# A change to a kernel

A Trainium2 kernel in raw Bass. Each change is traced through the code before it is run; then its result is given, and at the end why.

## The inputs

From the reference program:

~~~python
kernel_name = 'mk_decoder_preln_d1_seqx_r8_2435d9'
~~~

The reference program's inputs, by name, type and shape:

~~~text
x: float32 [1, 1024, 128]
ctx_1024: float32 [1, 6404, 128]
mask_BxSxS2_ik0: int32 [1, 1024, 6404]
L0_attn_W_q: float32 [128, 128]
L0_attn_W_k: float32 [128, 128]
L0_attn_W_v: float32 [128, 128]
L0_attn_W_o: float32 [128, 128]
L0_attn_W_down_kv: float32 [128, 32]
L0_attn_W_up_k: float32 [32, 128]
L0_attn_W_up_v: float32 [32, 128]
L0_xattn_W: float32 [128, 128]
L0_xattn_b: float32 [128]
L0_ffn_w_gate: float32 [352, 128]
L0_ffn_w_up: float32 [352, 128]
L0_ffn_w_down: float32 [128, 352]
~~~

## The kernel

This version passes the check below. Parts that the changes do not touch are left out, as marked.

~~~python
from contextlib import ExitStack
import numpy as np
import concourse.bass as bass
from concourse import mybir
ALU = mybir.AluOpType
ACT = mybir.ActivationFunctionType
AX = mybir.AxisListType
F32 = mybir.dt.float32
BF16 = mybir.dt.bfloat16
I32 = mybir.dt.int32
F32R = mybir.dt.float32r
P = 128
BANK = 512
HEADS = 16
LAMBDA_DECAY = 0.01
NEG = -1000000.0
LN_EPS = 1e-5
BLOCK = 16
PARTS = 3
SLOTS = 5
PART_ROWS = 72
MATH_ROWS = 112
SHIFT_ROW = 112
FULL_ROWS = SHIFT_ROW + PARTS
HG = 4
VW = 32
def decoder_layer(nc, x, ctx, mask, w_q, w_k, w_v, w_o, w_down_kv, w_up_k, w_up_v,
                  xw, xb, w_gate, w_up, w_down, out):
    S, D = x.shape[1], x.shape[2]
    S2 = ctx.shape[1]
    DL = w_down_kv.shape[1]
    FF = w_gate.shape[0]
    HD = D // HEADS
    NT = S // P
    NG = HEADS // HG
    NH = S // BANK
    TPB = BANK // P
    NK = -(-S2 // P)
    NKF = S2 // P
    KREM = S2 - NKF * P
    NC = -(-S2 // BANK)
    MP = 2 * BANK
    NMP = -(-S2 // MP)
    NF = -(-FF // P)
    SCALE = float(D) ** -0.5
    MID_TOKEN = S // 2
    ROUNDER = 1.5 * 2.0 ** 22
    TIE_DOWN = 1.0 - 2.0 ** -22
    NKW = FF // P
    assert FF > NKW * P
    assert D == P and HD == 8 and KREM > 0
    UNITS = HG * TPB
    BLKS = NH * NT
    PAIRS = NG * BLKS // 2
    PU = 2 * HG + 1
    MAX_LEAD = 7
    MEM_UNIT = 8
    MEM_LAG = 2
    EARLY_PAIR = PAIRS - 3
    WARM_UP = 28
    KEEP_WARM = 4
    LEAD = 7
    with ExitStack() as stack:
        def sb(name, shape, dt=F32):
            return stack.enter_context(nc.sbuf_tensor(name, shape, dt))
        def sem(name):
            return stack.enter_context(nc.semaphore(name))
        PS = stack.enter_context(nc.psum_tensor("banks", [P, 8, BANK], F32))
        k_scratch = nc.dram_tensor("key_parts", [2, SLOTS, HD, HEADS, S], BF16, kind="Internal").ap()
        q_scratch = nc.dram_tensor("query_parts", [2, NH, PARTS, HD, HEADS, BANK], BF16, kind="Internal").ap()
        ident = sb("ident", [P, P])
        wq_sb = sb("wq_sb", [P, D]); wo_sb = sb("wo_sb", [P, D])
        xw_sb = sb("xw_sb", [P, D]); xwT = sb("xwT", [P, D]); xb_sb = sb("xb_sb", [P, 1])
        half_neg = sb("half_neg", [P, NT])
# ... lines 75 to 87 left out
        EXP_W = 2 * BANK
        NE = -(-S2 // EXP_W)
        esum = sb("esum", [P, NT, NE]); rden = sb("rden", [P, NT])
        with ExitStack() as first_stack:
            def sb0(name, shape, dt=F32):
                return first_stack.enter_context(nc.sbuf_tensor(name, shape, dt))
            xT = sb0("xT", [P, S])
            iota_i = sb0("iota_i", [P, S], I32); iota_d = sb0("iota_d", [P, 2 * S - P], I32)
            sb0("pad_first", [P, NK * P - 4 * S + P])
            parts_sb = sb0("operand_parts", [P, 4, PARTS, S], BF16)
        memT_lo = sb("memT_lo", [P, NK * P], F32R)
        memT_hi = sb("memT_hi", [P, NK * P], F32R)
# ... lines 100 to 103 left out
        NB = 2
        with ExitStack() as self_stack:
            def sb1(name, shape, dt=F32):
                return self_stack.enter_context(nc.sbuf_tensor(name, shape, dt))
# ... lines 108 to 110 left out
            v_ext = sb1("v_ext", [P, NT, HEADS, VW])
            decay = sb1("decay", [P, 2 * S - P])
        OPB = 4 * HG * S // 2
        logits_0 = sb("logits_0", [P, S2])
        pT = sb("pT", [P, 3, BANK]); sb("pad_0", [P, OPB - S2 - 3 * BANK])
        mem = sb("mem", [P, NK, D])
        fa = sb("fa", [P, 4, FF]); sb("pad_1", [P, OPB - NK * D - 4 * FF])
        logits_1 = sb("logits_1", [P, S2])
        fb = sb("fb", [P, 4, FF]); sb("pad_2", [P, (2 * HG + 2 + NG * NH) * BANK - S2 - 4 * FF])
        NRING = 4
# ... lines 121 to 123 left out
        def operand(buf, which):
            return ops[buf][:, which, :, :]
        QL, KL, QU, KU = range(4)
        SPLIT_ORDER = (KL, QL, QU, KU)
        turn_of = SPLIT_ORDER.index
        def queries(buf, which, half):
            return ops[buf][:, which, :, :].rearrange("p h n -> p (h n)").rearrange(
                "p (a h n) -> p a h n", a=NH, h=HG)[:, half, :, :]
        def mask_room(n, w):
            return mask_0[:, 0:w] if n == 0 else mring[:, (n - 1) % NRING, 0:w]
        def early_turn(k):
            return (None, 1, 2, 4, -1, 5, -1, 6)[k] if 0 <= k < 8 else -1
        def logits_sb(t):
            return (logits_0, logits_1)[t % 2]
        def ffn_weights():
            both = wg_raw[:, :, :].rearrange("p (a n) d -> p a (n d)", a=2)
            return ((both[:, 0, :], NF * D // BLOCK), (both[:, 1, :], NF * D // BLOCK), (wd_raw[:, :], FF // BLOCK))
        def weight_room(i):
            nb = ffn_weights()[i][1]
            small = turnT[:, :, :].rearrange("p a n -> p (a n)").rearrange("p (w a n) -> p w a n", w=4, a=2)
            return [small[:, i, 0, 0:nb], small[:, i, 1, 0:nb]] + [
                a[:, 0:nb * BLOCK] for a in (wguT[:, :, :].rearrange("p a n -> p (a n)"),
                                             wdT[:, :, :].rearrange("p j n -> p (j n)"),
                                             hT[:, :, :].rearrange("p j n -> p (j n)"))]
        wk_sb, wv_sb, wdn_sb = decay[:, 0:D], decay[:, D:2 * D], decay[:, 2 * D:2 * D + DL]
        wuk_sb, wuv_sb = decay[0:DL, 3 * D:4 * D], decay[0:DL, 4 * D:5 * D]
        ident_n = qc_hi[:, 1, :]
        zero_rows, one_rows = oT[0:MATH_ROWS - PART_ROWS, 0, :].bitcast(BF16), oT[0:PARTS, 1, :].bitcast(BF16)
        flat = lambda a: a.rearrange("p a b -> p (a b)")
        e_minus, e_plus = flat(probs[:, 0:2, :]), flat(probs[:, 2:4, :])
        scaled = [probs[:, 4, :], probs[:, 5, :]]
        wq_dh, wuk_dh = probs[:, 6, 0:D], probs[0:DL, 6, D:2 * D]
        wkvT, wdnT = probs[:, 6, 2 * D:3 * D], probs[0:DL, 6, 3 * D:4 * D]
        w_lift, w_rec = probs[:, 7, 0:2 * D], probs[:, 7, 2 * D:4 * D]
        s_x = sem("x_loaded"); s_w = sem("weights_loaded"); s_wk = sem("kv_weights_loaded"); s_mem = sem("mem_loaded"); s_fw = sem("ffn_loaded")
        s_ident = sem("ident_ready"); s_iota = sem("iota_ready"); s_iota2 = sem("iota_clamped")
        s_tab = sem("tables_ready"); s_one = [sem(f"ones_loaded_{b}") for b in range(NB)]; s_pool = sem("pool_chain"); s_const = sem("constant_rows_ready"); s_idc = sem("identity_copy_ready")
        s_var = sem("variance_ready"); s_rstd = sem("rstd_ready"); s_xn = sem("xn_ready")
        s_wsum = sem("kv_weights_summed"); s_wl = sem("weights_laid_out")
        s_wp = sem("weight_product_psum"); s_wc = sem("weight_product_taken")
# ... lines 164 to 168 left out
        s_mt = sem("memT_psum_ready"); s_mtc = sem("memT_psum_taken")
# ... lines 170 to 173 left out
        s_st = sem("scoresT_ready"); s_p = sem("probs_ready"); s_sel = sem("diag_selected")
# ... lines 175 to 185 left out
        s_fwq = sem("ffn_weight_quantized"); s_fsc = sem("ffn_weight_scales_ready"); s_fwt = sem("ffn_weightT_psum"); s_fwc = sem("ffn_weightT_taken")
# ... lines 187 to 191 left out
        def unit(b, i):
            half, pair, odd = b // NT, b % NT // 2, b % 2
            head = i // 2 + 2 * ((i + odd) % 2)
            on = i % 2 == 0
            return head, (half if on else 1 - half) * TPB + pair, half
        def max_slot(mu):
            return (mu + max(mu - 1, 0) // UNITS) % 2
        def rows_slot(hg):
            return (hg + 1) % 2
        def attn_turn(t, c):
            first = NC - LEAD + 1
            return (t + 3, c - first) if c >= first else (t + 2, c + NC - first)
        def chunk(c):
            return c * BANK, min(BANK, S2 - c * BANK)
        def tiles_of(c):
            return [(k, min(P, S2 - k * P)) for k in range(c * TPB, min((c + 1) * TPB, NK))]
        ROW_BANKS = (4, 5, 7)
        EARLY_AFTER = (2, 4, 7, 8)
        def logits_bank(n):
            return n % 4 if n < NC else n % 2
        def store(sp, t):
            sp.wait_ge(s_f12, t + 1)
            sp.dma_start(out[0, t * P:(t + 1) * P, :], x_sb[:, t, :]).then_inc(s_out, 16)
        @block.sync
        def _(sp):
            sp.dma_start(x_sb[:, :, :], x[0].rearrange("(t p) d -> p t d", p=P)).then_inc(s_x, 16)
            for dst, src in ((wq_sb, w_q), (xw_sb, xw), (wo_sb, w_o)):
                sp.dma_start(dst[:, :], src).then_inc(s_w, 16)
            sp.dma_start(xb_sb[:, :], xb.rearrange("(p a) -> p a", a=1)).then_inc(s_w, 16)
            def store_parts(w):
                if w in (KL, KU):
                    for part, ready in ((0, s_hi), (1, s_mid), (2, s_lo)):
                        sp.wait_ge(ready, NH * (turn_of(w) + 1))
                        for slot in range(part, SLOTS, PARTS):
                            sp.dma_start(k_scratch[w // 2, slot].rearrange("d h n -> (d h) n"),
                                         parts_sb[:, w, part, :]).then_inc(s_scr[w], 16)
                    return
                sp.wait_ge(s_lo, NH * (turn_of(w) + 1))
                for half in range(NH):
                    sp.dma_start(q_scratch[w // 2, half].rearrange("a d h n -> (d h) a n"),
                                 parts_sb[:, w, :, half * BANK:(half + 1) * BANK]).then_inc(s_scr[w], 16)
            def load_constants(b):
                for w in range(4):
                    sp.dma_start(ops[b][PART_ROWS:MATH_ROWS, w, :, :],
                                 zero_rows.unsqueeze(1).broadcast_to([MATH_ROWS - PART_ROWS, HG, S])).then_inc(s_one[b], 16)
                for w in (KL, KU):
                    sp.dma_start(ops[b][SHIFT_ROW:FULL_ROWS, w, :, :],
                                 one_rows.unsqueeze(1).broadcast_to([PARTS, HG, S])).then_inc(s_one[b], 16)
            def load_operand(g, w):
                if g == 0:
                    sp.wait_ge(s_scr[w], 16 * (SLOTS if w in (KL, KU) else NH))
                for s in range(PARTS):
                    rows = operand(g % NB, w)[s * PARTS * HD:(s + 1) * PARTS * HD, :, :]
                    if w in (KL, KU):
                        src = k_scratch[w // 2, s:s + PARTS, :, g * HG:(g + 1) * HG].rearrange("a d h n -> (a d) h n")
                    else:
                        rows = rows.rearrange("p h n -> p (h n)").rearrange("p (a m) -> p a m", a=NH)
                        src = q_scratch[w // 2, :, :, :, g * HG:(g + 1) * HG].rearrange("f a d h n -> (a d) f (h n)")
                    sp.dma_start(rows, src).then_inc(s_op[w // 2][g % NB], 16)
            def load_mem():
                sp.dma_start(mem[:, 0:NKF, :], ctx[0, 0:NKF * P].rearrange("(t p) d -> p t d", p=P)).then_inc(s_mem, 16)
                sp.dma_start(mem[0:KREM, NKF, :], ctx[0, NKF * P:S2]).then_inc(s_mem, 16)
            def load_shift(hg):
                g, half = hg // NH, hg % NH
                sp.wait_ge(s_sp, hg + 1)
                for w in (QL, QU):
                    for i in range(PARTS):
                        row = queries(g % NB, w, half)[SHIFT_ROW + i:SHIFT_ROW + i + 1, :, :]
                        sp.dma_start(row.rearrange("p h (t q) -> p (h t) q", q=P),
                                     shift_parts[:, i, :]).then_inc(s_sh[hg % 2], 16)
            sp.wait_ge(s_const, 1)
            load_constants(0)
            store_parts(KL)
            store_parts(QL)
            load_operand(0, KL)
            load_operand(0, QL)
            load_mem()
            store_parts(QU)
            store_parts(KU)
            load_operand(0, QU)
            load_operand(0, KU)
            sp.wait_ge(s_mt, NC)
            load_constants(1)
            load_operand(1, KL)
            load_operand(1, QL)
            load_shift(0)
# ... lines 278 to 281 left out
            for hg in range(3, NG * NH):
                if hg % NH == 1 and hg // NH + 1 < NG:
                    g = hg // NH + 1
                    sp.wait_ge(s_st, (g - 1) * PU * BLKS // 2)
                    for w in (KL, QL, QU, KU):
                        load_operand(g, w)
                load_shift(hg)
            sp.wait_ge(s_mxd, NG * NH * UNITS)
            sp.dma_start(mask_room(0, MP), mask[0, 0:P, 0:MP]).then_inc(s_mk0, 16)
            sp.wait_ge(s_st, PAIRS * PU)
            load_mem()
            for t in range(NT + 1):
                for m in range(NMP if t < NT else 0):
                    n = t * NMP + m
                    if n == 0:
                        continue
                    if n == 1:
                        sp.wait_ge(s_pu, PAIRS)
                    if n > NRING:
                        sp.wait_ge(s_mu, n - NRING + 1)
# ... lines 302 to 310 left out
        def _(pool):
            chain = [0]
            def link(ins):
                chain[0] += 1
                ins.then_inc(s_pool, 1)
                pool.wait_ge(s_pool, chain[0])
            link(pool.memset(ident[:, :], 1.0))
            pool.affine_select(out=ident[:, :], in_=ident[:, :], compare_op=ALU.is_equal, fill=0.0, base=0,
                               pattern=[[-1, P]], channel_multiplier=1).then_inc(s_ident, 1)
            pool.wait_ge(s_ident, 1)
            link(pool.memset(half_neg[:, :], -0.5))
            pool.iota(iota_i[:, 0:S], pattern=[[1, S]], base=-MID_TOKEN, channel_multiplier=0).then_inc(s_iota, 1)
            pool.wait_ge(s_iota, 1)
            link(pool.memset(v_ext[:, :, :, :], 0.0))
            pool.memset(v_ext[:, :, :, HD:HD + 1], 1.0).then_inc(s_vclear, 1)
            pool.wait_ge(s_vclear, 1)
            pool.wait_ge(s_var, 1)
            pool.tensor_tensor(rstd[:, :], mv[:, :, 1], half_neg[:, :], ALU.pow).then_inc(s_rstd, 1)
            pool.wait_ge(s_rstd, 1)
            pool.wait_ge(s_xn, NH)
            pool.iota(iota_d[:, :], pattern=[[-1, 2 * S - P]], base=S - P, channel_multiplier=1).then_inc(s_iota, 1)
            pool.wait_ge(s_iota, 2)
            link(pool.memset(wg_raw[FF - NKW * P:P, :, :].rearrange("p (a n) d -> p a n d", a=2)[:, :, NKW, :], 0.0))
            pool.dma_start(wd_raw[:, :], w_down).then_inc(s_fw, 16)
            for i, w in enumerate((w_gate, w_up)):
                full = FF // P
                pool.dma_start(wg_raw[:, i * NF:i * NF + full, :],
                               w[0:full * P].rearrange("(t p) d -> p t d", p=P)).then_inc(s_fw, 16)
                pool.dma_start(wg_raw[0:FF - full * P, i * NF + full, :], w[full * P:FF]).then_inc(s_fw, 16)
            for i, (x, nb) in enumerate(ffn_weights()):
                sc, inv, v, pw, s2 = weight_room(i)
                wide = lambda a: a.unsqueeze(2).broadcast_to([P, nb, BLOCK])
                b3 = lambda a: a.rearrange("p (b k) -> p b k", k=BLOCK)
                pool.wait_ge(s_fsc, i + 1)
                link(pool.tensor_tensor(b3(v), b3(x), wide(inv), ALU.mult))
                link(pool.tensor_tensor(pw, v, v, ALU.mult))
                link(pool.tensor_scalar(s2, pw, 16.0, 2.0, ALU.is_ge, ALU.mult))
                link(pool.tensor_scalar(pw, pw, 4.0, 1.0, ALU.is_ge, ALU.add))
                link(pool.tensor_tensor(pw, pw, s2, ALU.add))
                link(pool.tensor_scalar(pw, pw, ROUNDER, 0.0, ALU.mult, ALU.add))
                link(pool.tensor_tensor(v, v, pw, ALU.add))
                link(pool.tensor_tensor(v, v, pw, ALU.subtract))
                pool.tensor_tensor(b3(x), b3(v), wide(sc), ALU.mult).then_inc(s_fwq, 1)
                pool.wait_ge(s_fwq, i + 1)
            def rstd_of(t, ready, done):
                pool.wait_ge(ready, t + 1)
                pool.tensor_tensor(rstd[:, t:t + 1], mv[:, t, 1:2], half_neg[:, t:t + 1], ALU.pow).then_inc(done, 1)
                pool.wait_ge(done, t + 1)
            for n in range(PAIRS):
                d0 = 2 * n % NT // 2 * P
                for j in (0, 2, 4, 6):
                    diag = probs[:, j, d0:d0 + P]
                    pool.wait_ge(s_p, n * PU + j + 1)
                    pool.affine_select(out=diag, in_=diag, compare_op=ALU.is_ge, fill=0.0, base=0,
                                       pattern=[[1, P]], channel_multiplier=-1).then_inc(s_sel, 1)
                pool.wait_ge(s_p, (n + 1) * PU)
                upper = probs[:, 2 * HG + n % 2, :].rearrange("p (h q) -> p h q", h=HG)
                pool.affine_select(out=upper, in_=upper, compare_op=ALU.is_ge, fill=0.0, base=-1,
                                   pattern=[[0, HG], [-1, P]], channel_multiplier=1).then_inc(s_sel, 1)
                if n == EARLY_PAIR:
                    rstd_of(0, s_o6, s_o7)
            def mask_piece(n):
                w = min(MP, S2 - (n % NMP) * MP)
                if n == 0:
                    pool.wait_ge(s_mk0, 16)
                else:
                    pool.wait_ge(s_mk[(n - 1) % NRING], 16 * ((n - 1) // NRING + 1))
                src = mask_room(n, w)
                pool.tensor_scalar(src.bitcast(F32), src, -1.0, -NEG, ALU.add, ALU.mult).then_inc(s_ma, 1)
                pool.wait_ge(s_ma, n + 1)
            for n in range(NMP + 1 + LEAD // 2):
# ... lines 382 to 398 left out
        def _(act):
# ... lines 400 to 421 left out
            def high_and_middle(w):
                for half in range(NH):
                    cols = slice(half * BANK, (half + 1) * BANK)
                    act.wait_ge(s_scaled, NH * turn_of(w) + half + 1)
                    act.activation(parts_sb[:, w, 0, cols], scaled[half], ACT.Copy).then_inc(s_hi, 1)
                for half in range(NH):
                    cols = slice(half * BANK, (half + 1) * BANK)
                    act.wait_ge(s_rem, NH * turn_of(w) + half + 1)
                    act.activation(parts_sb[:, w, 1, cols], scaled[half], ACT.Copy).then_inc(s_mid, 1)
# ... lines 431 to 444 left out
            def mem_high(c):
                k0, kw = chunk(c)
                act.wait_ge(s_mt, c + 1)
                if c == 0:
                    for w in range(4):
                        act.wait_ge(s_scr[w], 16 * (SLOTS if w in (KL, KU) else NH))
                act.activation(memT_hi[:, k0:k0 + kw], PS[:, c % 4, 0:kw], ACT.Copy).then_inc(s_mhi, 1)
            def mem_low(c):
                k0, kw = chunk(c)
                act.wait_ge(s_mls, c + 1)
                act.activation(memT_lo[:, k0:k0 + kw], PS[:, c % 4, 0:kw], ACT.Copy).then_inc(s_mlo, 1)
            for step in range(NC + MEM_LAG):
                if step < NC:
                    mem_high(step)
                if step >= MEM_LAG:
                    mem_low(step - MEM_LAG)
            def take_oT(half):
                act.wait_ge(s_pu, NT // 2 * (half + 1))
                if half == 0:
                    act.wait_ge(s_one[1], 96)
                act.activation(oT[:, half, :], PS[:, 3, :], ACT.Copy).then_inc(s_ot, 1)
            def attn_step(t, c):
                if c == 1:
                    if t == 0:
                        act.wait_ge(s_fwq, 3)
                    act.wait_ge(s_o3, t + 1)
                    act.activation(turnT[:, 0, :], PS[:, 6, 0:P], ACT.Copy).then_inc(s_o4, 1)
                if c == 5:
                    act.wait_ge(s_o9, t + 1)
                    act.activation(turnT[:, 1, :], PS[:, 6, 2 * P:3 * P], ACT.Copy).then_inc(s_o10, 1)
                if c == 6:
                    act.wait_ge(s_q1, t + 1)
                    if t >= 2:
                        act.wait_ge(s_lg, NC * (t - 1))
                    act.activation(qc[:, t % 2, :], PS[:, 6, 3 * P:4 * P], ACT.Identity,
                                   bias=xb_sb[:, 0:1]).then_inc(s_qb, 1)
                    act.wait_ge(s_qb, t + 1)
                    act.activation(qc_hi[:, t % 2, :], qc[:, t % 2, :], ACT.Copy).then_inc(s_q2, 1)
# ... lines 483 to 497 left out
            def exp_piece(t, e):
                act.wait_ge(s_nm, t + 1)
                w = min(EXP_W, S2 - e * EXP_W)
                y = logits_sb(t)[:, e * EXP_W:e * EXP_W + w]
                act.activation(y, y, ACT.Exp, bias=neg_max[:, t:t + 1],
                               accum_out=esum[:, t, e:e + 1]).then_inc(s_e, 1)
            def take_pT(t, c):
                n = t * NC + c
                act.wait_ge(s_pt, n + 1)
                if n >= 3:
                    act.wait_ge(s_ov, n - 2)
                full = [k for k, kw in tiles_of(c) if kw == P]
                o = len(full) * P
                last = act.activation(pT[:, n % 3, 0:o], PS[:, 2 + n % 2, 0:o], ACT.Copy)
                if len(full) < len(tiles_of(c)):
                    last = act.activation(pT[0:KREM, n % 3, o:o + P], PS[0:KREM, 2 + n % 2, o:o + P], ACT.Copy)
                last.then_inc(s_pc, 1)
            def ffn_weight(n):
                act.wait_ge(s_fwt, n + 1)
                if n < 2 * NF:
                    i, j = n // NF, n % NF
                    w = min(P, FF - j * P)
                    act.activation(wguT[:, i, j * P:j * P + w], PS[:, 7, 0:w], ACT.Copy).then_inc(s_fwc, 1)
                else:
                    for j in range(NF):
                        w = min(P, FF - j * P)
                        last = act.activation(wdT[0:w, j, :], PS[0:w, 7, j * P:(j + 1) * P], ACT.Copy)
                    last.then_inc(s_fwc, 1)
# ... lines 526 to 559 left out
        def _(dve):
            chain = [0]
            def link(ins):
                chain[0] += 1
                ins.then_inc(dch, 1)
                dve.wait_ge(dch, chain[0])
            def moments(t, src):
                link(dve.bn_stats(stats[:, t, :], src))
                link(dve.bn_aggr(mv[:, t, :], stats[:, t, :]))
            dve.memset(one_rows, 1.0)
            dve.memset(zero_rows, 0.0).then_inc(s_const, 1)
            dve.wait_ge(s_x, 16)
            for t in range(NT):
                dve.bn_stats(stats[:, t, :], x_sb[:, t, :])
# ... lines 574 to 576 left out
            link(last)
            dve.tensor_scalar(mv[:, :, 1], mv[:, :, 1], LN_EPS, None, ALU.add).then_inc(s_var, 1)
            dve.wait_ge(s_wk, 16 * 5)
            dve.tensor_tensor(wk_sb[:, :], wk_sb[:, :], wv_sb[:, :], ALU.add).then_inc(s_wsum, 1)
            dve.wait_ge(s_rstd, 1)
            for t in range(NT):
                last = dve.tensor_scalar(xn[:, t, :], x_sb[:, t, :], mv[:, t, 0:1], rstd[:, t:t + 1],
# ... lines 584 to 586 left out
            def scale_operand(w, half):
                b, scale = (2, SCALE) if w in (QL, QU) else (0, 1.0)
                e = e_minus if w in (QL, KU) else e_plus
                dve.wait_ge(s_kq, half + 1 + (NH if w in (QL, QU) else 0))
                if turn_of(w) > 0:
                    dve.wait_ge(s_lo, NH * turn_of(w) + half - 1)
                dve.scalar_tensor_tensor(scaled[half], PS[:, b + half, :], scale, e[:, half * BANK:(half + 1) * BANK],
                                         ALU.mult, ALU.mult).then_inc(s_scaled, 1)
# ... lines 595 to 609 left out
            def max_unit(mu):
                qt = (mu // UNITS) % NH * TPB + mu % TPB
                dve.wait_ge(s_mx, mu + 1)
                off = S - P - qt * P
                rows = PS[:, 4 + 2 * max_slot(mu):6 + 2 * max_slot(mu), :].rearrange("p a b -> p (a b)")
                dve.tensor_tensor_reduce(out=rows, in0=rows,
                                         in1=decay[:, off:off + S], scale=1.0, scalar=-3.0e38,
                                         op0=ALU.mult, op1=ALU.max,
                                         accum_out=row_max[:, mu:mu + 1]).then_inc(s_mxd, 1)
            def weight_scales(i):
                x, nb = ffn_weights()[i]
                sc, inv = weight_room(i)[0:2]
                dve.wait_ge(s_fw, 80)
                link(dve.tensor_reduce(sc, x.rearrange("p (b k) -> p b k", k=BLOCK), axis=AX.X, op=ALU.max,
                                       apply_absolute_value=True))
                link(dve.tensor_scalar(sc, sc, 1.0 / 6.0, 1e-12, ALU.mult, ALU.max))
                link(dve.reciprocal(inv, sc))
                dve.tensor_scalar(inv, inv, TIE_DOWN, None, ALU.mult).then_inc(s_fsc, 1)
            def shift_split(g):
                dve.wait_ge(s_mT, g + 1)
                src = PS[0:UNITS, 4 + 2 * rows_slot(g), 0:P]
                if g >= 1:
                    dve.wait_ge(s_sh[(g - 1) % 2], 16 * 2 * PARTS * ((g - 1) // 2 + 1))
                link(dve.tensor_scalar(shift_parts[:, 0, :], src, -1.0, None, ALU.mult))
                link(dve.scalar_tensor_tensor(shift_r[:, 0, :], src, -1.0, shift_parts[:, 0, :], ALU.mult, ALU.subtract))
                link(dve.tensor_copy(shift_parts[:, 1, :], shift_r[:, 0, :]))
                dve.tensor_tensor(shift_parts[:, 2, :], shift_r[:, 0, :], shift_parts[:, 1, :], ALU.subtract).then_inc(s_sp, 1)
            for i in range(3):
                weight_scales(i)
            dve.wait_ge(s_tab, 3)
            def attn_rows(t):
                dve.wait_ge(s_o1, t + 1)
                rows = PS[:, ROW_BANKS[t % 3], :].rearrange("p (h v) -> p h v", v=VW)
                link(dve.reciprocal(head_rcp[:, :], rows[:, :, HD]))
                dve.tensor_tensor(xn[:, t, :].rearrange("p (h d) -> p h d", d=HD), rows[:, :, 0:HD],
                                  head_rcp[:, :].unsqueeze(2).broadcast_to([P, HEADS, HD]), ALU.mult).then_inc(s_o2, 1)
                dve.wait_ge(s_o2, t + 1)
            def attn_step(t, c):
                if c == 2:
                    dve.wait_ge(s_o5, t + 1)
                    link(dve.tensor_tensor(x_sb[:, t, :], x_sb[:, t, :], PS[:, 6, P:2 * P], ALU.add))
                    moments(t, x_sb[:, t, :])
                    dve.tensor_scalar(mv[:, t, 1:2], mv[:, t, 1:2], LN_EPS, None, ALU.add).then_inc(s_o6, 1)
                if c == 4:
                    dve.wait_ge(s_o7, t + 1)
                    dve.tensor_scalar(xn[:, t, :], x_sb[:, t, :], mv[:, t, 0:1], rstd[:, t:t + 1],
                                      ALU.subtract, ALU.mult).then_inc(s_o8, 1)
                if c == 7:
                    dve.wait_ge(s_q2, t + 1)
                    dve.tensor_tensor(qc_lo[:, t % 2, :], qc[:, t % 2, :], qc_hi[:, t % 2, :].bitcast(F32),
                                      ALU.subtract).then_inc(s_ql, 1)
            def max_turn(mu):
                if mu >= UNITS and mu % UNITS == 1 and mu < NG * NH * UNITS + UNITS:
                    shift_split(mu // UNITS - 1)
                if mu < NG * NH * UNITS:
                    max_unit(mu)
            for mu in range(NG * NH * UNITS + 2):
                max_turn(mu)
            for k in range(8):
                step = early_turn(k)
                if step is None:
# ... lines 671 to 673 left out
            def masked(n):
# ... lines 675 to 681 left out
                elif n == 0:
                    dve.wait_ge(s_st, PAIRS * PU)
                elif n == NC:
                    dve.wait_ge(s_o1, NT)
# ... lines 686 to 695 left out
            def finish_tile(t):
                dve.wait_ge(s_e, NE * (t + 1))
                link(dve.tensor_reduce(rden[:, t:t + 1], esum[:, t, :], axis=AX.X, op=ALU.add))
                link(dve.reciprocal(rden[:, t:t + 1], rden[:, t:t + 1]))
                dve.wait_ge(s_ov, NC * (t + 1))
                dve.scalar_tensor_tensor(x_sb[:, t, :], PS[:, 4 + t % 2, 0:D], rden[:, t:t + 1], x_sb[:, t, :],
                                         ALU.mult, ALU.add).then_inc(s_x3, 1)
                dve.wait_ge(s_x3, t + 1)
# ... lines 704 to 771 left out
        def _(pe):
            def mm(o, a, b, start=True, stop=True, alone=False):
                return pe.matmul(o, a, b, start=start, stop=stop, skip_group_check=alone)
            pe.wait_ge(s_ident, 1)
            def keep_warm(n):
                for _ in range(n):
                    pe.transpose(PS[:, 3, 0:P], ident[:, :], ident[:, :])
# ... lines 779 to 806 left out
            last.then_inc(s_v, 1)
            pe.transpose(PS[:, 4, 0:P], xw_sb[:, :], ident[:, :]).then_inc(s_xwp, 1)
            def max_unit(mu):
                hg, h = mu // UNITS, mu % UNITS // TPB
                g, qt = hg // NH, hg % NH * TPB + mu % TPB
                if hg >= 1 and mu % UNITS == 1:
                    pe.wait_ge(s_mxd, mu)
                elif hg >= 1 and mu % UNITS == 2:
                    pe.wait_ge(s_sp, hg)
                elif mu >= 2:
                    pe.wait_ge(s_mxd, mu - 1)
                if mu % UNITS == 0 and hg % NH == 0:
                    pe.wait_ge(s_op[0][g % NB], 16 * 6 * (g // NB + 1))
                    pe.wait_ge(s_one[g % NB], 96)
                ql, kl = queries(g % NB, QL, hg % NH), operand(g % NB, KL)
                j = mu % TPB
                for i in range(NH):
                    last = mm(PS[:, 4 + 2 * max_slot(mu) + i, :], ql[0:MATH_ROWS, h, j * P:(j + 1) * P],
                              kl[0:MATH_ROWS, h, i * BANK:(i + 1) * BANK])
                last.then_inc(s_mx, 1)
            def max_rows(g):
                pe.wait_ge(s_mxd, UNITS * (g + 1))
                pe.transpose(PS[0:UNITS, 4 + 2 * rows_slot(g), 0:P], row_max[:, g * UNITS:(g + 1) * UNITS], ident[:, :]).then_inc(s_mT, 1)
            def scores(n, j):
                u = n * PU + j
                gb = 2 * n + j // HG % 2
                g, b = gb // BLKS, gb % BLKS
                if j == 0 and gb % NT == 0:
                    hg = gb // NT
                    if b == 0:
                        pe.wait_ge(s_op[1][g % NB], 16 * 6 * (g // NB + 1))
                    pe.wait_ge(s_sh[hg % 2], 16 * 2 * PARTS * (hg // 2 + 1))
                if u >= 3:
# ... lines 840 to 842 left out
                def side(kq, h, kt, cols, **more):
                    qs, ks = (QL, KL) if kq == "lower" else (QU, KU)
                    return mm(bank[:, cols] if kq != "diag" else bank[:, h * P:(h + 1) * P],
                              operand(g % NB, ks)[0:FULL_ROWS, h, kt * P:(kt + 1) * P],
                              queries(g % NB, qs, half)[0:FULL_ROWS, h, cols], **more)
# ... lines 848 to 862 left out
            def pv(gb):
                g, b = gb // BLKS, gb % BLKS
                pe.wait_ge(s_p, gb // 2 * PU + gb % 2 * HG + HG)
                pe.wait_ge(s_sel, gb // 2 * 5 + gb % 2 * 2 + 2)
                if b % NT == 0 and gb > 0:
                    pe.wait_ge(s_ot, gb // NT)
                for i in range(HG):
                    h, kt, _ = unit(b, i)
                    last = pe.matmul(PS[h * VW:(h + 1) * VW, 3, :], v_ext[:, kt, g * HG + h, :],
                                     probs[:, (gb % 2) * HG + i, :], start=(b % NT == 0), stop=(b % NT == NT - 1),
                                     skip_group_check=True)
                last.then_inc(s_pv, 1)
            def pv_diag(n):
                g, b = 2 * n // BLKS, 2 * n % BLKS
                kt = b // NT * TPB + b % NT // 2
                d0 = kt % TPB * P
                pe.wait_ge(s_sel, (n + 1) * 5)
                for h in range(HG):
                    last = pe.matmul(PS[h * VW:(h + 1) * VW, 3, d0:d0 + P], v_ext[:, kt, g * HG + h, :],
                                     probs[:, 2 * HG + n % 2, h * P:(h + 1) * P], start=False, stop=True, skip_group_check=True)
                last.then_inc(s_pu, 1)
            def mem_tiles(c):
                if c == 0:
                    pe.wait_ge(s_mem, 32)
                if c >= 4:
                    pe.wait_ge(s_mlo, c - 3)
                for k, kw in tiles_of(c):
                    j = k % TPB
                    last = pe.matmul(PS[:, c % 4, j * P:j * P + kw], mem[0:kw, k, :], ident[0:kw, 0:kw],
                                     start=(j == 0), stop=True, is_transpose=True, skip_group_check=True)
                last.then_inc(s_mt, 1)
            def mem_rest(c):
                k0, kw = chunk(c)
                pe.wait_ge(s_mhi, c + 1)
                pe.matmul(PS[:, c % 4, 0:kw], ident_n, memT_hi[:, k0:k0 + kw], start=False, stop=True,
                          skip_group_check=True).then_inc(s_mls, 1)
            pe.wait_ge(s_vt, 1)
            pe.wait_ge(s_xwc, 1)
            pe.wait_ge(s_idc, 1)
            pe.wait_ge(s_tab, 3)
            def max_turn(mu):
                behind = mu % UNITS if mu >= UNITS else UNITS
                if behind == 1 and mu < NG * NH * UNITS + UNITS:
                    max_rows(mu // UNITS - 1)
                    return
                first = mu - 1 if behind in (2, 3) else mu
                last = mu - 1 if behind == 2 else mu
                if mu < NG * NH * UNITS:
                    for m in range(first, last + 1):
                        max_unit(m)
            def attn_rows(t):
                if t % TPB == 0:
                    pe.wait_ge(s_ot, NG * NH - NH + t // TPB + 1)
                if t == 0:
                    pe.wait_ge(s_mxd, NG * NH * UNITS)
                    pe.wait_ge(s_sp, NG * NH)
                if t >= 3:
                    pe.wait_ge(s_o2, t - 2)
                for g in range(NG):
                    last = pe.transpose(PS[:, ROW_BANKS[t % 3], g * P:(g + 1) * P],
                                        oT[:, g * NH + t // TPB, (t % TPB) * P:(t % TPB + 1) * P], ident[:, :])
                last.then_inc(s_o1, 1)
            def attn_step(t, c):
                if c == 1:
                    pe.wait_ge(s_o2, t + 1)
                    if t >= 1:
                        pe.wait_ge(s_q2, t)
                    pe.transpose(PS[:, 6, 0:P], xn[:, t, :], ident[:, :]).then_inc(s_o3, 1)
                if c == 2:
                    pe.wait_ge(s_o4, t + 1)
                    mm(PS[:, 6, P:2 * P], turnT[:, 0, :], wo_sb[:, :]).then_inc(s_o5, 1)
                if c == 5:
                    pe.wait_ge(s_o8, t + 1)
                    pe.transpose(PS[:, 6, 2 * P:3 * P], xn[:, t, :], ident[:, :]).then_inc(s_o9, 1)
                if c == 6:
                    pe.wait_ge(s_o10, t + 1)
                    mm(PS[:, 6, 3 * P:4 * P], xwT[:, :], turnT[:, 1, :]).then_inc(s_q1, 1)
            def early(k):
                step = early_turn(k)
                if step is None:
                    attn_rows(0)
                else:
                    attn_step(0, step)
# ... lines 946 to 994 left out
            def probs_T(t, c):
                n = t * NC + c
                if n >= 2:
                    pe.wait_ge(s_pc, n - 1)
                pe.wait_ge(s_e, t * NE + c * BANK // EXP_W + 1)
                for k, kw in tiles_of(c):
                    j = k % TPB
                    last = pe.transpose(PS[0:kw, 2 + n % 2, j * P:(j + 1) * P],
                                        logits_sb(t)[:, k * P:k * P + kw], ident[:, :])
                last.then_inc(s_pt, 1)
            def pv_chunk(n):
                t, c = n // NC, n % NC
                pe.wait_ge(s_pc, n + 1)
                if n == 0:
                    pe.wait_ge(s_mem, 64)
                if c == 0 and t >= 2:
                    pe.wait_ge(s_x3, t - 1)
                for k, kw in tiles_of(c):
                    j = k % TPB
                    last = mm(PS[:, 4 + t % 2, 0:D], pT[0:kw, n % 3, j * P:(j + 1) * P], mem[0:kw, k, :],
                              start=(k == 0), stop=(k == NK - 1))
                last.then_inc(s_ov, 1)
            def ffn_weight(n):
                pe.wait_ge(s_fwq, 3)
                if n >= 1:
                    pe.wait_ge(s_fwc, n)
                if n < 2 * NF:
                    rows = min(P, FF - (n % NF) * P)
                    last = pe.transpose(PS[:, 7, 0:rows], wg_raw[0:rows, n, :], ident[0:rows, 0:rows])
                else:
                    for j in range(NF):
                        w = min(P, FF - j * P)
                        last = pe.transpose(PS[0:w, 7, j * P:(j + 1) * P], wd_raw[:, j * P:j * P + w], ident[:, :])
                last.then_inc(s_fwt, 1)
# ... lines 1029 to 1079 left out
_INS = ["x", "ctx_1024", "mask_BxSxS2_ik0", "L0_attn_W_q", "L0_attn_W_k", "L0_attn_W_v", "L0_attn_W_o",
        "L0_attn_W_down_kv", "L0_attn_W_up_k", "L0_attn_W_up_v", "L0_xattn_W", "L0_xattn_b",
        "L0_ffn_w_gate", "L0_ffn_w_up", "L0_ffn_w_down"]
def kernel(**inputs):
# ... lines 1084 to 1087 left out
    for name in _INS:
        a = np.ascontiguousarray(inputs[name])
        arrays[f"in_{name}"] = a
        args.append(nc.dram_tensor(f"in_{name}", a.shape, mybir.dt.from_np(a.dtype), kind="ExternalInput").ap())
    shape = inputs["x"].shape
    out = nc.dram_tensor("out_0", shape, F32, kind="ExternalOutput").ap()
# ... lines 1094 to 1097 left out
~~~

## The check

Each version is built for the chip and then run in the instruction-level simulator with its race detector on. The run must end, and the outputs must be finite and agree with the reference within bounds. A version can fail by a data race, a semaphore race, a deadlock, NaN or inf, wrong values, a read of memory that it has not written, or a refusal by the build. The simulator fills memory that was never written with NaN and refuses most reads of bytes that still belong to an earlier tile.

## Change 1, to the kernel above

~~~diff
--- before.py
+++ after.py
@@ -17,8 +17,9 @@
 LN_EPS = 1e-5
 BLOCK = 16
 PARTS = 3
-SLOTS = 5
-PART_ROWS = 72
+SLOTS = 2 * PARTS - 1
+CLEAR_ROW = 64
+ONES_PAIR = 1.0 + 127.0 * 2.0 ** -16
 MATH_ROWS = 112
 SHIFT_ROW = 112
 FULL_ROWS = SHIFT_ROW + PARTS
@@ -54,6 +55,9 @@
     PAIRS = NG * BLKS // 2
     PU = 2 * HG + 1
     MAX_LEAD = 7
+    MEM_FRONT = 19
+    SCALE_UNITS = (28, 36, 44)
+    QUANT_PAIR = 3
     MEM_UNIT = 8
     MEM_LAG = 2
     EARLY_PAIR = PAIRS - 3
@@ -93,7 +97,8 @@
                 return first_stack.enter_context(nc.sbuf_tensor(name, shape, dt))
             xT = sb0("xT", [P, S])
             iota_i = sb0("iota_i", [P, S], I32); iota_d = sb0("iota_d", [P, 2 * S - P], I32)
-            sb0("pad_first", [P, NK * P - 4 * S + P])
+            mem_front = sb0("mem_front", [P, MEM_FRONT, D])
+            sb0("pad_first", [P, NK * P - 4 * S + P - MEM_FRONT * D])
             parts_sb = sb0("operand_parts", [P, 4, PARTS, S], BF16)
         memT_lo = sb("memT_lo", [P, NK * P], F32R)
         memT_hi = sb("memT_hi", [P, NK * P], F32R)
@@ -111,10 +116,10 @@
             v_ext = sb1("v_ext", [P, NT, HEADS, VW])
             decay = sb1("decay", [P, 2 * S - P])
         OPB = 4 * HG * S // 2
+        mem = sb("mem", [P, NK, D])
+        fa = sb("fa", [P, 4, FF]); sb("pad_0", [P, OPB - NK * D - 4 * FF])
         logits_0 = sb("logits_0", [P, S2])
-        pT = sb("pT", [P, 3, BANK]); sb("pad_0", [P, OPB - S2 - 3 * BANK])
-        mem = sb("mem", [P, NK, D])
-        fa = sb("fa", [P, 4, FF]); sb("pad_1", [P, OPB - NK * D - 4 * FF])
+        pT = sb("pT", [P, 3, BANK]); sb("pad_1", [P, OPB - S2 - 3 * BANK])
         logits_1 = sb("logits_1", [P, S2])
         fb = sb("fb", [P, 4, FF]); sb("pad_2", [P, (2 * HG + 2 + NG * NH) * BANK - S2 - 4 * FF])
         NRING = 4
@@ -148,16 +153,21 @@
         wk_sb, wv_sb, wdn_sb = decay[:, 0:D], decay[:, D:2 * D], decay[:, 2 * D:2 * D + DL]
         wuk_sb, wuv_sb = decay[0:DL, 3 * D:4 * D], decay[0:DL, 4 * D:5 * D]
         ident_n = qc_hi[:, 1, :]
-        zero_rows, one_rows = oT[0:MATH_ROWS - PART_ROWS, 0, :].bitcast(BF16), oT[0:PARTS, 1, :].bitcast(BF16)
+        mem_back = oT[:, :, :].rearrange("p a (t d) -> p (a t) d", d=D)
+        assert MEM_FRONT + NG * NH * BANK // D == NK
+        def first_mem(k, rows):
+            return mem_front[0:rows, k, :] if k < MEM_FRONT else mem_back[0:rows, k - MEM_FRONT, :]
+        def spare_rows(b, w):
+            return ops[b][CLEAR_ROW:P, w, :, :].rearrange("p h n -> p (h n)").bitcast(F32)
         flat = lambda a: a.rearrange("p a b -> p (a b)")
         e_minus, e_plus = flat(probs[:, 0:2, :]), flat(probs[:, 2:4, :])
         scaled = [probs[:, 4, :], probs[:, 5, :]]
         wq_dh, wuk_dh = probs[:, 6, 0:D], probs[0:DL, 6, D:2 * D]
         wkvT, wdnT = probs[:, 6, 2 * D:3 * D], probs[0:DL, 6, 3 * D:4 * D]
         w_lift, w_rec = probs[:, 7, 0:2 * D], probs[:, 7, 2 * D:4 * D]
-        s_x = sem("x_loaded"); s_w = sem("weights_loaded"); s_wk = sem("kv_weights_loaded"); s_mem = sem("mem_loaded"); s_fw = sem("ffn_loaded")
+        s_x = sem("x_loaded"); s_w = sem("weights_loaded"); s_wk = sem("kv_weights_loaded"); s_mem = sem("mem_loaded"); s_mf = sem("first_mem_front_loaded"); s_mb = sem("first_mem_back_loaded"); s_fw = sem("ffn_loaded")
         s_ident = sem("ident_ready"); s_iota = sem("iota_ready"); s_iota2 = sem("iota_clamped")
-        s_tab = sem("tables_ready"); s_one = [sem(f"ones_loaded_{b}") for b in range(NB)]; s_pool = sem("pool_chain"); s_const = sem("constant_rows_ready"); s_idc = sem("identity_copy_ready")
+        s_tab = sem("tables_ready"); s_spare = [sem(f"spare_rows_set_{b}") for b in range(NB)]; s_qz = sem("query_rows_cleared"); s_pool = sem("pool_chain"); s_idc = sem("identity_copy_ready")
         s_var = sem("variance_ready"); s_rstd = sem("rstd_ready"); s_xn = sem("xn_ready")
         s_wsum = sem("kv_weights_summed"); s_wl = sem("weights_laid_out")
         s_wp = sem("weight_product_psum"); s_wc = sem("weight_product_taken")
@@ -230,16 +240,13 @@
                 for half in range(NH):
                     sp.dma_start(q_scratch[w // 2, half].rearrange("a d h n -> (d h) a n"),
                                  parts_sb[:, w, :, half * BANK:(half + 1) * BANK]).then_inc(s_scr[w], 16)
-            def load_constants(b):
-                for w in range(4):
-                    sp.dma_start(ops[b][PART_ROWS:MATH_ROWS, w, :, :],
-                                 zero_rows.unsqueeze(1).broadcast_to([MATH_ROWS - PART_ROWS, HG, S])).then_inc(s_one[b], 16)
-                for w in (KL, KU):
-                    sp.dma_start(ops[b][SHIFT_ROW:FULL_ROWS, w, :, :],
-                                 one_rows.unsqueeze(1).broadcast_to([PARTS, HG, S])).then_inc(s_one[b], 16)
             def load_operand(g, w):
                 if g == 0:
                     sp.wait_ge(s_scr[w], 16 * (SLOTS if w in (KL, KU) else NH))
+                if g < NB:
+                    sp.wait_ge(s_spare[g], 2 + 2 * g)
+                if g == 0 and w in (QL, QU):
+                    sp.wait_ge(s_qz, 2)
                 for s in range(PARTS):
                     rows = operand(g % NB, w)[s * PARTS * HD:(s + 1) * PARTS * HD, :, :]
                     if w in (KL, KU):
@@ -259,19 +266,18 @@
                         row = queries(g % NB, w, half)[SHIFT_ROW + i:SHIFT_ROW + i + 1, :, :]
                         sp.dma_start(row.rearrange("p h (t q) -> p (h t) q", q=P),
                                      shift_parts[:, i, :]).then_inc(s_sh[hg % 2], 16)
-            sp.wait_ge(s_const, 1)
-            load_constants(0)
+            sp.dma_start(mem_front[:, :, :], ctx[0, 0:MEM_FRONT * P].rearrange("(t p) d -> p t d", p=P)).then_inc(s_mf, 16)
+            sp.dma_start(mem_back[:, 0:NKF - MEM_FRONT, :],
+                         ctx[0, MEM_FRONT * P:NKF * P].rearrange("(t p) d -> p t d", p=P)).then_inc(s_mb, 16)
+            sp.dma_start(mem_back[0:KREM, NKF - MEM_FRONT, :], ctx[0, NKF * P:S2]).then_inc(s_mb, 16)
             store_parts(KL)
             store_parts(QL)
             load_operand(0, KL)
             load_operand(0, QL)
-            load_mem()
             store_parts(QU)
             store_parts(KU)
             load_operand(0, QU)
             load_operand(0, KU)
-            sp.wait_ge(s_mt, NC)
-            load_constants(1)
             load_operand(1, KL)
             load_operand(1, QL)
             load_shift(0)
@@ -286,10 +292,10 @@
                     for w in (KL, QL, QU, KU):
                         load_operand(g, w)
                 load_shift(hg)
+            sp.wait_ge(s_st, (NG - 1) * PU * BLKS // 2)
+            load_mem()
             sp.wait_ge(s_mxd, NG * NH * UNITS)
             sp.dma_start(mask_room(0, MP), mask[0, 0:P, 0:MP]).then_inc(s_mk0, 16)
-            sp.wait_ge(s_st, PAIRS * PU)
-            load_mem()
             for t in range(NT + 1):
                 for m in range(NMP if t < NT else 0):
                     n = t * NMP + m
@@ -321,12 +327,15 @@
             link(pool.memset(half_neg[:, :], -0.5))
             pool.iota(iota_i[:, 0:S], pattern=[[1, S]], base=-MID_TOKEN, channel_multiplier=0).then_inc(s_iota, 1)
             pool.wait_ge(s_iota, 1)
+            pool.memset(spare_rows(0, KL), ONES_PAIR).then_inc(s_spare[0], 1)
+            pool.memset(spare_rows(0, KU), ONES_PAIR).then_inc(s_spare[0], 1)
+            pool.wait_ge(s_spare[0], 2)
+            pool.wait_ge(s_var, 1)
+            pool.tensor_tensor(rstd[:, :], mv[:, :, 1], half_neg[:, :], ALU.pow).then_inc(s_rstd, 1)
+            pool.wait_ge(s_rstd, 1)
             link(pool.memset(v_ext[:, :, :, :], 0.0))
             pool.memset(v_ext[:, :, :, HD:HD + 1], 1.0).then_inc(s_vclear, 1)
             pool.wait_ge(s_vclear, 1)
-            pool.wait_ge(s_var, 1)
-            pool.tensor_tensor(rstd[:, :], mv[:, :, 1], half_neg[:, :], ALU.pow).then_inc(s_rstd, 1)
-            pool.wait_ge(s_rstd, 1)
             pool.wait_ge(s_xn, NH)
             pool.iota(iota_d[:, :], pattern=[[-1, 2 * S - P]], base=S - P, channel_multiplier=1).then_inc(s_iota, 1)
             pool.wait_ge(s_iota, 2)
@@ -337,21 +346,32 @@
                 pool.dma_start(wg_raw[:, i * NF:i * NF + full, :],
                                w[0:full * P].rearrange("(t p) d -> p t d", p=P)).then_inc(s_fw, 16)
                 pool.dma_start(wg_raw[0:FF - full * P, i * NF + full, :], w[full * P:FF]).then_inc(s_fw, 16)
-            for i, (x, nb) in enumerate(ffn_weights()):
+            for w, value in ((KL, ONES_PAIR), (QL, 0.0), (QU, 0.0), (KU, ONES_PAIR)):
+                pool.memset(spare_rows(1, w), value).then_inc(s_spare[1], 1)
+            pool.wait_ge(s_spare[1], 4)
+            def quantize_weight(i, step):
+                x, nb = ffn_weights()[i]
                 sc, inv, v, pw, s2 = weight_room(i)
                 wide = lambda a: a.unsqueeze(2).broadcast_to([P, nb, BLOCK])
                 b3 = lambda a: a.rearrange("p (b k) -> p b k", k=BLOCK)
-                pool.wait_ge(s_fsc, i + 1)
-                link(pool.tensor_tensor(b3(v), b3(x), wide(inv), ALU.mult))
-                link(pool.tensor_tensor(pw, v, v, ALU.mult))
-                link(pool.tensor_scalar(s2, pw, 16.0, 2.0, ALU.is_ge, ALU.mult))
-                link(pool.tensor_scalar(pw, pw, 4.0, 1.0, ALU.is_ge, ALU.add))
-                link(pool.tensor_tensor(pw, pw, s2, ALU.add))
-                link(pool.tensor_scalar(pw, pw, ROUNDER, 0.0, ALU.mult, ALU.add))
-                link(pool.tensor_tensor(v, v, pw, ALU.add))
-                link(pool.tensor_tensor(v, v, pw, ALU.subtract))
-                pool.tensor_tensor(b3(x), b3(v), wide(sc), ALU.mult).then_inc(s_fwq, 1)
-                pool.wait_ge(s_fwq, i + 1)
+                if step == 0:
+                    pool.wait_ge(s_fsc, i + 1)
+                    link(pool.tensor_tensor(b3(v), b3(x), wide(inv), ALU.mult))
+                    link(pool.tensor_tensor(pw, v, v, ALU.mult))
+                if step == 1:
+                    link(pool.tensor_scalar(s2, pw, 16.0, 2.0, ALU.is_ge, ALU.mult))
+                if step == 2:
+                    link(pool.tensor_scalar(pw, pw, 4.0, 1.0, ALU.is_ge, ALU.add))
+                if step == 3:
+                    link(pool.tensor_tensor(pw, pw, s2, ALU.add))
+                    link(pool.tensor_scalar(pw, pw, ROUNDER, 0.0, ALU.mult, ALU.add))
+                if step == 4:
+                    link(pool.tensor_tensor(v, v, pw, ALU.add))
+                if step == 5:
+                    link(pool.tensor_tensor(v, v, pw, ALU.subtract))
+                if step == 6:
+                    pool.tensor_tensor(b3(x), b3(v), wide(sc), ALU.mult).then_inc(s_fwq, 1)
+                    pool.wait_ge(s_fwq, i + 1)
             def rstd_of(t, ready, done):
                 pool.wait_ge(ready, t + 1)
                 pool.tensor_tensor(rstd[:, t:t + 1], mv[:, t, 1:2], half_neg[:, t:t + 1], ALU.pow).then_inc(done, 1)
@@ -367,6 +387,8 @@
                 upper = probs[:, 2 * HG + n % 2, :].rearrange("p (h q) -> p h q", h=HG)
                 pool.affine_select(out=upper, in_=upper, compare_op=ALU.is_ge, fill=0.0, base=-1,
                                    pattern=[[0, HG], [-1, P]], channel_multiplier=1).then_inc(s_sel, 1)
+                if 0 <= n - QUANT_PAIR < 21:
+                    quantize_weight((n - QUANT_PAIR) // 7, (n - QUANT_PAIR) % 7)
                 if n == EARLY_PAIR:
                     rstd_of(0, s_o6, s_o7)
             def mask_piece(n):
@@ -460,8 +482,6 @@
                     mem_low(step - MEM_LAG)
             def take_oT(half):
                 act.wait_ge(s_pu, NT // 2 * (half + 1))
-                if half == 0:
-                    act.wait_ge(s_one[1], 96)
                 act.activation(oT[:, half, :], PS[:, 3, :], ACT.Copy).then_inc(s_ot, 1)
             def attn_step(t, c):
                 if c == 1:
@@ -566,8 +586,8 @@
             def moments(t, src):
                 link(dve.bn_stats(stats[:, t, :], src))
                 link(dve.bn_aggr(mv[:, t, :], stats[:, t, :]))
-            dve.memset(one_rows, 1.0)
-            dve.memset(zero_rows, 0.0).then_inc(s_const, 1)
+            dve.memset(spare_rows(0, QL), 0.0).then_inc(s_qz, 1)
+            dve.memset(spare_rows(0, QU), 0.0).then_inc(s_qz, 1)
             dve.wait_ge(s_x, 16)
             for t in range(NT):
                 dve.bn_stats(stats[:, t, :], x_sb[:, t, :])
@@ -634,8 +654,6 @@
                 link(dve.scalar_tensor_tensor(shift_r[:, 0, :], src, -1.0, shift_parts[:, 0, :], ALU.mult, ALU.subtract))
                 link(dve.tensor_copy(shift_parts[:, 1, :], shift_r[:, 0, :]))
                 dve.tensor_tensor(shift_parts[:, 2, :], shift_r[:, 0, :], shift_parts[:, 1, :], ALU.subtract).then_inc(s_sp, 1)
-            for i in range(3):
-                weight_scales(i)
             dve.wait_ge(s_tab, 3)
             def attn_rows(t):
                 dve.wait_ge(s_o1, t + 1)
@@ -664,6 +682,8 @@
                 if mu < NG * NH * UNITS:
                     max_unit(mu)
             for mu in range(NG * NH * UNITS + 2):
+                if mu in SCALE_UNITS:
+                    weight_scales(SCALE_UNITS.index(mu))
                 max_turn(mu)
             for k in range(8):
                 step = early_turn(k)
@@ -817,7 +837,7 @@
                     pe.wait_ge(s_mxd, mu - 1)
                 if mu % UNITS == 0 and hg % NH == 0:
                     pe.wait_ge(s_op[0][g % NB], 16 * 6 * (g // NB + 1))
-                    pe.wait_ge(s_one[g % NB], 96)
+                    pe.wait_ge(s_spare[g % NB], 2 + 2 * (g % NB))
                 ql, kl = queries(g % NB, QL, hg % NH), operand(g % NB, KL)
                 j = mu % TPB
                 for i in range(NH):
@@ -883,12 +903,14 @@
                 last.then_inc(s_pu, 1)
             def mem_tiles(c):
                 if c == 0:
-                    pe.wait_ge(s_mem, 32)
+                    pe.wait_ge(s_mf, 16)
+                if c == MEM_FRONT // TPB:
+                    pe.wait_ge(s_mb, 32)
                 if c >= 4:
                     pe.wait_ge(s_mlo, c - 3)
                 for k, kw in tiles_of(c):
                     j = k % TPB
-                    last = pe.matmul(PS[:, c % 4, j * P:j * P + kw], mem[0:kw, k, :], ident[0:kw, 0:kw],
+                    last = pe.matmul(PS[:, c % 4, j * P:j * P + kw], first_mem(k, kw), ident[0:kw, 0:kw],
                                      start=(j == 0), stop=True, is_transpose=True, skip_group_check=True)
                 last.then_inc(s_mt, 1)
             def mem_rest(c):
@@ -1006,7 +1028,7 @@
                 t, c = n // NC, n % NC
                 pe.wait_ge(s_pc, n + 1)
                 if n == 0:
-                    pe.wait_ge(s_mem, 64)
+                    pe.wait_ge(s_mem, 32)
                 if c == 0 and t >= 2:
                     pe.wait_ge(s_x3, t - 1)
                 for k, kw in tiles_of(c):
~~~

### Trace

1. Hunks in diff order.
- Constants: `SLOTS` is still 5; `PART_ROWS` goes; `CLEAR_ROW`, `ONES_PAIR`, `MEM_FRONT`, `SCALE_UNITS` and `QUANT_PAIR` arrive.
- `mem_front` is carved from `pad_first`.
- `mem`+`fa` swap places with `logits_0`+`pT`.
- `mem_back` views `oT`; `spare_rows` views rows 64..127 of `ops`; `s_mf`, `s_mb`, `s_spare` and `s_qz` replace `s_one` and `s_const`.
- SP: constant DMAs go, first context loads move to the start, and the only `load_mem` waits on a smaller `s_st`.
- Pool: K spare memsets come in, `v_ext` clears later, and quantization is spread over pairs.
- ACT loses the `s_one[1]` wait. DVE clears Q rows and moves `weight_scales` into the max loop.
- PE: waits on `s_spare`, `s_mf`, `s_mb`, and `s_mem` at 32.

2. Sizes. The assertion gives NK = 19 + NG\*NH\*4. With S = 1024, NH = 2, NT = 8, NG = 4, this is NK = 51, NKF = 50, NC = 13, UNITS = 16, PAIRS = 32. `pad_first` was 6528-4096+128 = 2560 words; 19\*128 = 2432 leaves 128, so the total is the same. OPB is 8192 words: `mem` with `fa` and its pad fills one, `logits_0` (at most 6528) plus `pT` 1536 fits the other. Later addresses do not move.

3. Does `ONES_PAIR` spell two bf16 ones? 127\*2^-16 is 16256 units of 2^-23, which is 0x3F80, so the word is 0x3F803F80. Both halves are bf16 1.0. Rows 72..111 now have K = 1 against Q = 0, so the product stays 0. Rows 112..114 have K = 1 against the shift, as before. `max_unit` reads rows 0:112 and `scores` 0:115, so nothing reads rows 115..127. The memset operand is [64, 2048] F32 in SBUF from partition 64: the row is 16384 bf16, even, so the view divides evenly, and the Trainium skill lets Pool and VectorE write SBUF.

4. Can a load of rows 64..71 meet the memset? `load_operand(0, KL)` waits `s_spare[0]` at 2, the total of two Pool increments; QL and QU also wait `s_qz` at 2, the total from DVE. For g = 1 the threshold is 2+2 = 4, with four Pool memsets. Every wait takes a full total, so partial counts cannot satisfy it. PE waits `s_spare` directly; the Q clear reaches it through `s_op`, whose DMAs SP issues after `s_qz`, and through later DVE increments such as `s_mxd`. `load_shift` follows those waits on SP. Groups 2 and 3 overwrite rows 0..71 and shift rows only, so the constants survive.

5. Who writes `first_mem` before it is read? `mem_front` receives 19 tiles, one increment, `s_mf` 16 at c = 0. `mem_back` receives 31 tiles and the KREM rows at index 31, two increments, `s_mb` 32 at c = 19//4 = 4. Chunk 4 holds tiles 16..19, and tile 19 is the first in `mem_back`. Chunk 12 reads tiles 48, 49 and KREM rows of 50. All are written.

6. `mem_front` shares words 3968..6399 of `memT_lo`. The first overlapping write is `mem_low(7)`, columns 3584..4095. It waits `s_mls` at 8, raised by PE's `mem_rest(7)`; tiles of `mem_front` were last read in `mem_tiles(4)`. `mem_rest(7)` needs `mem_high(7)`, hence `mem_tiles(7)`, and the Trainium skill's TensorE page says matmuls complete in program order. The overlap is ordered.

7. `mem_back` shares `oT`. Could `take_oT(0)` overwrite unread context? On ACT the whole mem loop is printed before `take_oT`, and `mem_low(12)` waits `s_mls` at 13, after every `mem_tiles`. The removed `s_one[1]` wait protected constant rows that no longer live there.

8. The first load used to sit behind `load_operand(0, QL)`. Did that order PSUM banks 0..3? `scale_operand` reads banks 0 and 1 last for KU, which the old load did not cover either. The `mem_tiles` call position is left out; `mem_high(0)` still waits every `s_scr`. Printed lines show no order that depended on the old load time for these banks.

9. Is `mem` safe in `ops[0]`? SP waits `s_st` at 3\*9\*8 = 216, which is every score of groups 0..2. Group 2 is the last user of `ops[0]`; its max units precede its scores through `s_sp` and `s_sh`, and its shift DMAs finished before those scores. Group 3 uses `ops[1]`. `logits_0` now overlays `ops[1]`, and `masked(0)` waits `s_st` at PAIRS\*PU = 288. `pT` is written after `s_pt`, behind the logits. `pv_chunk` waits `s_mem` at 32, two DMAs. No hole appears.

10. Could spread quantization deadlock? At pair 3 Pool waits `s_fsc` 1, which DVE raises before `max_turn(28)`. A stalled Pool first blocks `pv` of pair 4. But `scores(4, 0)` starts hg 1 and waits `s_sh[1]`, which needs `shift_split(1)`, run by DVE at mu = 33, after 28. So PE issues the max units DVE needs before it can meet pair 4's `s_sel`. Pair 3's five selects are issued before the wait. Pair 10 wants mu 36 while pair 8 already needs mu 49; pair 17 wants mu 44. `weight_scales` waits `s_fw` 80, five DMAs that Pool issues earlier.

11. Scratch lifetime: `weight_room` uses `turnT`, `wguT`, `wdT`, `hT` until pair 23. ACT's first `turnT` copy waits `s_fwq` 3, and PE's `ffn_weight` too. Early `attn_rows(0)` needs `s_ot` 7, after pair 27, so `s_fwq` is reachable by then. Inside `quantize_weight` each link waits its own count, so steps split over pairs stay ordered; n runs 3..23, three by seven steps.

12. Startup: Pool now waits `s_var` before clearing `v_ext`. `s_var` needs only `s_x` and DVE work, with no printed need of `v_ext`, and `s_vclear` is still raised after both memsets. SP's `s_spare[1]` wait needs Pool past `s_xn`, which does not rest on `load_operand(1, ...)`. No cycle.

13. Weighing: no fault was found. The riskiest new access is the `load_mem` into `ops[0]` while group 3 is still scoring, closed by `sp.wait_ge(s_st, (NG - 1) * PU * BLKS // 2)`. What remains open is the call order in left-out lines. The forecast is a pass.

Verdict before the run: it passes the check (chance of passing: 82 in 100).

### Result

The version passed the check. It also gave the right result on a Trainium2 chip.

## Why change 1 passed

A near version failed with a data race:

~~~text
RaceCondition: Serialization hazard (Pool instruction with Q7 core 0 writing SBUF partitions 64-79 then Pool instruction with Q7 core 4 writing SBUF partitions 64-79): the earlier instruction is Pool instruction #11 and engine Pool is only synchronized with Pool instructions through #9 when the current instruction issues; two Q7 cores both reading, or both writing, the same 16 SBUF partitions at the same time can corrupt data and hang the Pool engine (seen on trn2 hardware). Make the Pool engine wait for the earlier instruction's completion before it issues the current one.
Earlier instruction:
[cut]
~~~

From that version to this one (the hunks that bear on the fault; 3 others are left out):

~~~diff
--- before.py
+++ after.py
@@ -328,4 +330,5 @@
             pool.memset(spare_rows(0, KL), ONES_PAIR).then_inc(s_spare[0], 1)
             pool.memset(spare_rows(0, KU), ONES_PAIR).then_inc(s_spare[0], 1)
+            pool.wait_ge(s_spare[0], 2)
             pool.wait_ge(s_var, 1)
             pool.tensor_tensor(rstd[:, :], mv[:, :, 1], half_neg[:, :], ALU.pow).then_inc(s_rstd, 1)
@@ -346,4 +349,5 @@
             for w, value in ((KL, ONES_PAIR), (QL, 0.0), (QU, 0.0), (KU, ONES_PAIR)):
                 pool.memset(spare_rows(1, w), value).then_inc(s_spare[1], 1)
+            pool.wait_ge(s_spare[1], 4)
             def quantize_weight(i, step):
                 x, nb = ffn_weights()[i]
@@ -583,6 +587,6 @@
                 link(dve.bn_stats(stats[:, t, :], src))
                 link(dve.bn_aggr(mv[:, t, :], stats[:, t, :]))
-            dve.memset(spare_rows(0, QL), 0.0).then_inc(s_spare[0], 1)
-            dve.memset(spare_rows(0, QU), 0.0).then_inc(s_spare[0], 1)
+            dve.memset(spare_rows(0, QL), 0.0).then_inc(s_qz, 1)
+            dve.memset(spare_rows(0, QU), 0.0).then_inc(s_qz, 1)
             dve.wait_ge(s_x, 16)
             for t in range(NT):
~~~

The weakest place is Pool following its own memsets. `spare_rows` starts at `CLEAR_ROW`, 64, so Q7 core 0 writes partitions 64-79. The next Pool compute, `pool.tensor_tensor(rstd[:, :], ...)`, starts at partition 0, so core 4 writes 64-79. The deciding rule is in the message: two cores both writing the same 16 partitions need a completion wait between the instructions. The Trainium skill's GPSIMD page likewise says consecutive Pool instructions are not a barrier between cores.

In the near version the pair was `pool.memset(spare_rows(0, KU), ONES_PAIR)`, likely #11, then the `rstd` power; the message names no operands. `pool.wait_ge(s_var, 1)` stood between, but that is DVE's signal and says nothing about Pool's memsets.

Here `pool.wait_ge(s_spare[0], 2)` closes it. It is exact because DVE's two clears now raise `s_qz`; with four mixed increments, a count of 2 could have come from DVE.

`pool.wait_ge(s_spare[1], 4)` likewise makes Pool wait for the four `spare_rows(1, w)` memsets before the later Pool work, whose `affine_select` starts at partition 0; but that `affine_select` also stands behind a wait on `s_p`, which follows SP's own `s_spare[1]` wait through `s_sh[0]` and `s_st`, so this site was ordered already. That site is not run alone. The Pool memsets of one buffer, two for buffer 0 and four for buffer 1, all start at 64, so core numbering agrees between them.

The trace in hindsight. Step 4 came nearest the cause: it showed that each `s_spare` total comes only from Pool and that DVE has `s_qz`, but it used those counts only for SP, PE and row overlap. No step compared the start partition of the memsets with that of the next Pool instruction, so the Pool wait that decides the case, on `s_spare[0]`, went unused; step 12 looked at the same stretch only for startup order. Step 8 rested on the left-out place where `mem_tiles` is called. The pass settles the doubt about call order for these inputs.

To carry over. When a change adds Pool compute instructions that start at a partition other than 0, check that Pool waits for their completion, or drains explicitly, before its next instruction touching those partitions from another start, and that no other engine feeds the semaphore used unless the wait takes the full total.
